# A change to a kernel

A Trainium2 kernel in raw Bass. Each change is traced through the code before it is run; then its result is given, and at the end why.

## The inputs

From the reference program:

~~~python
kernel_name = 'mk_metaformer_d1_conv_nchw512_r4_4e329b'
~~~

The reference program's inputs, by name, type and shape:

~~~text
x: float32 [4, 128, 32, 32]
L0_conv_w_scale1: float32 [32, 128, 1, 1]
L0_conv_gn1_g: float32 [32]
L0_conv_gn1_b: float32 [32]
L0_conv_w_cata: float32 [9, 32, 3, 3]
L0_conv_w_catb: float32 [9, 32, 3, 3]
L0_conv_w_catc: float32 [9, 32, 3, 3]
L0_conv_w_catd: float32 [9, 32, 3, 3]
L0_conv_w_scale2: float32 [32, 160, 1, 1]
L0_conv_gn2_g: float32 [32]
L0_conv_gn2_b: float32 [32]
L0_conv_w_scale3: float32 [128, 32, 1, 1]
L0_conv_gn3_g: float32 [128]
L0_conv_gn3_b: float32 [128]
L0_ffn_gate_w: float32 [8, 128]
L0_ffn_w1: float32 [8, 512, 128]
L0_ffn_b1: float32 [8, 512]
L0_ffn_w2: float32 [8, 128, 512]
L0_ffn_b2: float32 [8, 128]
~~~

## The kernel

This version passes the check below. Parts that the changes do not touch are left out, as marked.

~~~python
from contextlib import ExitStack
import concourse.bass as bass
import numpy as np
from concourse import mybir
from concourse.alu_op_type import AluOpType as ALU
ACT = mybir.ActivationFunctionType
F32 = mybir.dt.float32
F16 = mybir.dt.float16
I32 = mybir.dt.int32
U32 = mybir.dt.uint32
AX_X = mybir.AxisListType.X
P = 128
B, C, HH, WW = 4, 128, 32, 32
HW = HH * WW
T = B * HW
CI = 32
KK = 9
DILS = (1, 4, 8, 12)
ND = len(DILS)
PAD = max(DILS)
WP = HH + 2 * PAD
HALF = HW // 2
RH = HH // 2
PT = HW // P
TT = T // P
E, HID = 8, 512
HC = HID // P
NQ = (2 * T + E * (P - 1)) // P
LN_C_EPS, GN_EPS, LN_T_EPS = 1e-6, 1e-5, 1e-5
SX = 2.0 ** 7
SW = 2.0 ** 8
SF = 2.0 ** 12
COLS = {}
def _cols():
    at = 0
    for name, n in (("gn", 6), ("w1", CI), ("gate", E), ("wcat", KK * ND * KK), ("w2", 5 * CI),
                    ("w3", C), ("ident", P), ("avg", P), ("group", P), ("fold", 4 * KK), ("iota8", E),
                    ("iotaq", NQ), ("row1", 1)):
        COLS[name] = (at, at + n)
        at += n
    return at
NS = _cols()
WX = {"w1": (0, HID), "w2": (HID, 2 * HID), "b1": (2 * HID, 2 * HID + HC), "b2": (2 * HID + HC, 2 * HID + HC + C)}
NWX = WX["b2"][1]
# ... lines 45 to 50 left out
    def put(name, value, rows=P):
        a, b = COLS[name]
        c32[:rows, a - base:b - base] = value
# ... lines 54 to 76 left out
def build(nc, x, small, c16, experts, out):
    ctx = ExitStack()
    with ctx:
        def sb(name, shape, dt=F32):
            return ctx.enter_context(nc.sbuf_tensor(name, shape, dt))
        def sem(name):
            return ctx.enter_context(nc.semaphore(name))
        X = sb("X", [P, T])
        prm = sb("prm", [P, NS])
        k16 = sb("k16", [P, NC16], F16)
        WALL = sb("WALL", [P, E, NWX])
        SCR = sb("SCR", [P, 2 * TT * C + NWX])
        RG = sb("RG", [P, P + E])
        WC1 = sb("WC1", [P, CI])
        WCS = sb("WCS", [P, 2, KK * ND * KK], F16)
        WCB = sb("WCB", [P, KK, ND, P // 2], F16)
        W2B = sb("W2B", [P, 5, P])
        W3Z = sb("W3Z", [P, B, P])
        MV = sb("MV", [P, 4, HW])
        MSQ, VAR, LOG = MV[:, 0, :], MV[:, 1, :], MV[:, 2:4, :]
        Z = sb("Z", [P, HW])
        RX = sb("RX", [P, 2 * WP * WP])
        XD = RX[:, 0:WP * WP].rearrange("p (h w) -> p h w", w=WP)
        XP = [RX[:, (2 + i) * WP * WP // 2:(3 + i) * WP * WP // 2].bitcast(F16).rearrange("p (h w) -> p h w", w=WP)
              for i in range(2)]
        HI = [slice(0, P // 2), slice(P // 2, P)]
        LO = HI[::-1]
        XTL = RX[:, 0:TT * (C + E)].rearrange("p (t n) -> p t n", t=TT)
        st = sb("st", [P, 2, 6])
        aff = sb("aff", [P, 16])
        FE = sb("FE", [P, 2, PT * B * KK])
        mx = sb("mx", [P, ND, PT * B])
        FHL = sb("FHL", [P, ND, PT * B * KK, 2], F16)
        FT = sb("FT", [P, ND, HW], F16)
        PR = sb("PR", [P, 8, HW])
        DIRECT = MV[:, 0:2, :]
        SUM1, SUM2, RING, OWN = PR[:, 0:2, :], PR[:, 2:4, :], PR[:, 4:7, :], PR[:, 7, :]
        R3 = PR[:, 0:4, :]
        XN = PR[:, 4:8, :].rearrange("p s (i n) -> p s i n", n=C)
        XSQ = PR[:, 0:T // HW, :].rearrange("p a n -> p (a n)")
        Y2 = Z
        Y3_BANK = (0, 2, 6, 0)
        TOKEN_BANK = (5, 2, 3)
        OHR = SCR[:, 0:TT * C].bitcast(F16).rearrange("p (n r) -> p n r", r=P)
        OHQ = PR[:, :, :].rearrange("p a n -> p (a n)")[:, 0:2 * TT * NQ].bitcast(F16).rearrange(
            "p (n v q) -> p n v q", v=2, q=NQ)
        OHN = 16
        YIN = SCR[:, 0:2 * TT * C].rearrange("p (j t c) -> p j t c", j=2, c=C)
        CMB = PR[:, 0:2, :].rearrange("p s (i n) -> p s i n", n=C)
        OUT = PR[:, 2:4, :]
# ... lines 127 to 144 left out
        NR = 8
        gidx, sidx = sb("gidx", [P, NR], I32), sb("sidx", [P, NR], I32)
        WE = SCR[:, TT * C:TT * C + 4 * NWX].rearrange("p (s n) -> p s n", s=4)
        GX = PR[:, 6, :].rearrange("p (r n) -> p r n", r=NR)
        XT = MV[:, 1, 0:4 * P].rearrange("p (s n) -> p s n", s=4)
        GF = MV[:, 0, :].rearrange("p (s n) -> p s n", s=2)
        YS = PR[:, 5, :].rearrange("p (r n) -> p r n", r=NR)
        PS = ctx.enter_context(nc.psum_tensor("PS", [P, 8, 512], F32))
        xr = nc.dram_tensor("token_rows", [T, C], F32).ap()
        yr = nc.dram_tensor("expert_rows", [2 * T, C], F32).ap()
        def prm_(name):
            a, b = COLS[name]
            return prm[:, a:b]
        def k16_(name):
            a, b = C16[name]
            return k16[:, a:b]
        def bank(i, n=512):
            return PS[:, i, 0:n]
        def banks2(i):
            return PS[:, i:i + 2, :].rearrange("p a n -> p (a n)")
        def tap_view(t, d, k, r0=0, rows=HH):
            oy, ox = PAD + d * (k // 3 - 1) + r0, PAD + d * (k % 3 - 1)
            return t[:, oy:oy + rows, ox:ox + WW]
        def plane(v):
            return v.rearrange("p (h w) -> p h w", w=WW)
        small_in, c16_in = sem("small_in"), sem("c16_in")
# ... lines 171 to 173 left out
        wc_ready = sem("wc_ready")
# ... lines 175 to 213 left out
        PLAN = ("SsDssEsss", "SsDssEsss", "SsDssEsss", "SsDsPEsPP")
        NPR = ND * KK
        def of_kind(kinds, n):
            return sum(1 for m in range(n) if PLAN[m // KK][m % KK] in kinds)
        FB_BANK = (2, 3, 4)
        def product_buffer(n):
            d, kind = n // KK, PLAN[n // KK][n % KK]
            return {"S": SUM2[:, d % 2, :], "D": SUM1[:, d % 2, :], "E": OWN, "s": RING[:, of_kind("s", n) % 3, :],
                    "P": DIRECT[:, of_kind("P", n) % 2, :]}[kind]
        TOP = 4
        LOGITS_AT = (10, 10, 12, 12, 12, 12, 12, 14, 14)
        BESIDE = [[] for _ in range(2 * NPR + 2 * KK)]
        ACCUMULATE = []
# ... lines 227 to 244 left out
        ACCUMULATE = [b[1:] for beside in BESIDE for b in beside if b[0] == "accumulate"]
        def accumulated(d, what):
            return 2 + [a[0:3] for a in ACCUMULATE].index((d, what, 1))
        TLEAD, OLAG = 2, 1
        WLEAD = 2
        SLAG = 7
        ILAG = 6
        NSTEP = NQ + OLAG
        def run_steps(engine, step):
            laps = (NQ - ILAG) // NR
            for s in range(2 * NR):
                step(s // NR, s % NR)
            with engine.Fori(2, laps) as i:
                for j in range(NR):
                    step(i, j)
            for s in range(NR * laps, NSTEP):
                step(s // NR, s % NR)
        def tile(i, j, ahead=0):
            return NR * i + (j + ahead), (j + ahead) % NR, i + (j + ahead) // NR
        def exists(q):
            return not isinstance(q, int) or 0 <= q < NQ
        def part(q_slot, name):
            a, b = WX[name]
            return WE[:, q_slot % 4, a:b]
        def at_least(engine, signal, value):
            if not isinstance(value, int) or value > 0:
                engine.wait_ge(signal, value)
# ... lines 272 to 307 left out
            def chain(ins):
                steps[0] += 1
                ins.then_inc(pool_step, 1)
                pool.wait_ge(pool_step, steps[0])
# ... lines 312 to 335 left out
            def gather(q, slot, lap):
                pool.wait_ge(gidx_ready, q + 1)
                pool.sem_inc(pool_held, 1)
                nc.gpsimd.indirect_dma_start(GX[:, slot, :], None, xr, bass.IndirectOffsetOnAxis(
                    ap=gidx[:, slot:slot + 1].bitcast(U32), axis=0)).then_inc(g_in[slot], 16)
            def scatter(q, slot, lap):
                pool.wait_ge(ys_done, q + 1)
                pool.sem_inc(pool_held, 1)
                nc.gpsimd.indirect_dma_start(yr, bass.IndirectOffsetOnAxis(ap=sidx[:, slot:slot + 1].bitcast(U32), axis=0),
                                             YS[:, slot, :], None, bounds_check=2 * T - 1,
                                             oob_is_err=False).then_inc(y_out[slot], 16)
            def step(i, j):
                if exists(tile(i, j)[0]):
                    gather(*tile(i, j))
                if exists(tile(i, j, -SLAG)[0]):
                    scatter(*tile(i, j, -SLAG))
# ... lines 352 to 357 left out
            def inverse_std(out_, var, done):
                steps[0] += 1
                nc.scalar.activation(out_, var, ACT.Ln).then_inc(ln_done, 1)
                act.wait_ge(ln_done, steps[0])
                nc.scalar.activation(out_, out_, ACT.Exp, scale=-0.5).then_inc(done, 1)
# ... lines 363 to 388 left out
            def evacuate_logits(d):
                act.wait_ge(logit_done, d + 1)
                if d >= 2:
                    act.wait_ge(tlog_done, d - 1)
                for h in range(2):
                    nc.scalar.activation(LOG[:, d % 2, h * HALF:(h + 1) * HALF], PS[:, h, :],
                                         ACT.Copy, scale=1.0 / (SX * SW)).then_inc(log_done, 1)
            def exponential(d):
                act.wait_ge(fsub_done, d + 1)
                nc.scalar.activation(FE[:, d % 2, :], FE[:, d % 2, :], ACT.Exp).then_inc(fexp_done, 1)
            def evacuate_filters(d):
                act.wait_ge(ft_done, d + 1)
                nc.scalar.activation(FT[0:8 * KK, d, :], PS[0:8 * KK, 5, :].bitcast(F16), ACT.Copy).then_inc(ftc_done, 1)
# ... lines 402 to 409 left out
            def relu3(images):
                part = slice(images[0], images[-1] + 1)
                act.wait_ge(gn3v_done, images[-1] + 1)
                inverse_std(mv3[:, 5, part], mv3[:, 4, part], gn3s_done)
                act.wait_ge(gn3a_done, images[-1] + 1)
                for b in images:
                    nc.scalar.activation(R3[:, b, :], banks2(Y3_BANK[b]), ACT.Relu,
                                         bias=mv3[:, 8, b:b + 1], scale=mv3[:, 7, b:b + 1]).then_inc(r3_done, 1)
            def evacuate_tokens(b):
                for g in range(b * PT // 2, (b + 1) * PT // 2):
                    act.wait_ge(tok_done, g + 1)
                    nc.scalar.activation(XTL[:, 2 * g:2 * g + 2, :].rearrange("p a n -> p (a n)"),
                                         PS[:, TOKEN_BANK[g % 3], 0:2 * (C + E)], ACT.Copy).then_inc(tokc_done, 1)
            def token_scale(b):
                act.wait_ge(tvar_done, b + 1)
                inverse_std(gw[:, 0, b * PT:(b + 1) * PT], ts[:, 1, b * PT:(b + 1) * PT], tstd_done)
            def token_norm(b):
                act.wait_ge(taff_done, b + 1)
                for t in range(b * PT, (b + 1) * PT):
                    nc.scalar.activation(XN[:, b, t % PT, :], XTL[:, t, 0:C], ACT.Identity, bias=nb[:, t:t + 1],
                                         scale=rN[:, t:t + 1]).then_inc(xn_done, 1)
# ... lines 431 to 449 left out
            def turned(q, slot, lap):
                act.wait_ge(xt_done, q + 1)
                nc.scalar.activation(XT[:, slot % 4, :], PS[:, slot % 2, 0:P], ACT.Copy).then_inc(xtc_done, 1)
            def gelu(q, slot, lap):
                act.wait_ge(h_done, q + 1)
                for c in range(HC):
                    last = nc.scalar.activation(GF[:, slot % 2, c * P:(c + 1) * P], PS[:, 2 + slot % 2, c * P:(c + 1) * P],
                                                ACT.Gelu, bias=part(slot, "b1")[:, c:c + 1])
                last.then_inc(gelu_done, 1)
            for q in range(TLEAD):
                turned(*tile(0, q))
            def step(i, j):
                if exists(tile(i, j)[0]):
                    gelu(*tile(i, j))
                if exists(tile(i, j, TLEAD)[0]):
                    turned(*tile(i, j, TLEAD))
# ... lines 466 to 478 left out
            def chain(ins):
                steps[0] += 1
                ins.then_inc(dve_step, 1)
                dve.wait_ge(dve_step, steps[0])
# ... lines 483 to 529 left out
            def softmax_top(d):
                tl = PS[:, 5, 0:PT * B * KK].rearrange("p (g k) -> p g k", k=KK)
                fe = FE[:, d % 2, :].rearrange("p (g k) -> p g k", k=KK)
                dve.wait_ge(tlog_done, d + 1)
                chain(nc.vector.tensor_reduce(mx[:, d, :], tl, AX_X, ALU.max))
                nc.vector.tensor_tensor(fe, tl, mx[:, d, :].unsqueeze(2).to_broadcast([P, PT * B, KK]),
                                        ALU.subtract).then_inc(fsub_done, 1)
            def softmax_end(d):
                fe = FE[:, d % 2, :].rearrange("p (g k) -> p g k", k=KK)
                hi, lo = (FHL[:, d, :, v].rearrange("p (g k) -> p g k", k=KK) for v in range(2))
                dve.wait_ge(fexp_done, d + 1)
                chain(nc.vector.tensor_reduce(mx[:, d, :], fe, AX_X, ALU.add))
                chain(nc.vector.reciprocal(mx[:, d, :], mx[:, d, :]))
                chain(nc.vector.scalar_tensor_tensor(fe, fe, SF, mx[:, d, :].unsqueeze(2).to_broadcast([P, PT * B, KK]),
                                                     ALU.mult, ALU.mult))
                chain(nc.vector.tensor_copy(hi, fe))
                nc.vector.tensor_tensor(lo, fe, hi, ALU.subtract).then_inc(fhl_done, 1)
# ... lines 547 to 581 left out
            def channel_stats(b):
                dve.wait_ge(y3_done, b + 1)
                for h in range(2):
                    last = nc.vector.bn_stats(st3[:, b, h, :], bank(Y3_BANK[b] + h))
                chain(last)
                chain(nc.vector.bn_aggr(mv3[:, 0:2, b], st3[:, b, :, :].rearrange("p a b -> p (a b)")))
            def channel_squares(a, b):
                m = mv3[:, :, a:b]
                chain(nc.vector.tensor_tensor(m[:, 2, :], m[:, 0, :], m[:, 0, :], ALU.mult))
                nc.vector.tensor_tensor(m[:, 1, :], m[:, 1, :], m[:, 2, :], ALU.add).then_inc(gs_done, b - a)
            def group_norm3(a, b):
                m = mv3[:, :, a:b]
                dve.wait_ge(gm_done, b)
                chain(nc.vector.tensor_copy(m[:, 2:4, :], bank(4, 2 * (b - a)).rearrange("p (v b) -> p v b", v=2)))
                chain(nc.vector.tensor_tensor(m[:, 4, :], m[:, 2, :], m[:, 2, :], ALU.mult))
                nc.vector.scalar_tensor_tensor(m[:, 4, :], m[:, 3, :], GN_EPS, m[:, 4, :], ALU.add,
                                               ALU.subtract).then_inc(gn3v_done, b - a)
                dve.wait_ge(gn3s_done, 1 + (a > 0))
                chain(nc.vector.tensor_scalar(m[:, 7, :], m[:, 5, :], gn[:, 4:5], None, ALU.mult))
                chain(nc.vector.tensor_tensor(m[:, 8, :], m[:, 7, :], m[:, 2, :], ALU.mult))
                nc.vector.tensor_scalar(m[:, 8, :], m[:, 8, :], -1.0, gn[:, 5:6], ALU.mult,
                                        ALU.add).then_inc(gn3a_done, b - a)
            def residual(b):
                s = slice(b * HW, (b + 1) * HW)
                dve.wait_ge(r3_done, b + 1)
                nc.vector.tensor_tensor(X[:, s], X[:, s], R3[:, b, :], ALU.add).then_inc(x1_done[b], 1)
            def token_stats(b):
                for i in range(PT):
                    if i % 2 == 0:
                        dve.wait_ge(tokc_done, (b * PT + i) // 2 + 1)
                    last = nc.vector.bn_stats(st4[:, b * PT + i, :], XTL[:, b * PT + i, 0:C])
                last.then_inc(tstat_done, 1)
            for b in range(3):
                channel_stats(b)
            channel_squares(0, 3)
            group_norm3(0, 3)
            residual(0)
            channel_stats(3)
            channel_squares(3, 4)
            residual(2)
            group_norm3(3, 4)
            token_stats(0)
            residual(3)
            token_stats(1)
            token_stats(2)
            def te(v):
                return v.rearrange("p (t e) -> p t e", e=E)
            L, eq, code, oh1, oh2 = (te(g8[:, k, :]) for k in range(5))
            flat8 = g8.rearrange("p k n -> p (k n)")
            zeros, sl = g8[:, 5, :], g8[:, 0, :]
            before = flat8[:, 6 * E * TT:7 * E * TT + 1]
            def choose(a, b):
                n = b - a
                i8 = prm_("iota8").unsqueeze(1).to_broadcast([P, n, E])
                def wide(v):
                    return v[:, a:b].unsqueeze(2).to_broadcast([P, n, E])
                def largest(L, top, first, onehot):
                    chain(nc.vector.tensor_reduce(top[:, a:b], L, AX_X, ALU.max))
                    chain(nc.vector.tensor_tensor(eq[:, a:b, :], L, wide(top), ALU.is_equal))
                    chain(nc.vector.scalar_tensor_tensor(code[:, a:b, :], eq[:, a:b, :], -float(E), i8, ALU.mult, ALU.add))
                    chain(nc.vector.tensor_reduce(first[:, a:b], code[:, a:b, :], AX_X, ALU.min))
                    chain(nc.vector.tensor_tensor(onehot[:, a:b, :], code[:, a:b, :], wide(first), ALU.is_equal))
                raw = XTL[:, a:b, C:C + E]
                largest(raw, gw[:, 1, :], gw[:, 6, :], oh1)
                chain(nc.vector.scalar_tensor_tensor(L[:, a:b, :], oh1[:, a:b, :], -1e30, raw, ALU.mult, ALU.add))
                largest(L[:, a:b, :], gw[:, 5, :], gw[:, 6, :], oh2)
            nc.vector.memset(zeros, 0.0).then_inc(zeros_done, 1)
            nc.vector.memset(before[:, 0:1], 0.0).then_inc(zeros_done, 1)
            choose(0, TT - PT)
            token_stats(3)
            choose(TT - PT, TT)
            et = "p (e t) -> p t e"
            nc.vector.tensor_tensor(mask16[:, :].rearrange(et, e=E), oh1, oh2, ALU.add).then_inc(mask_done, 1)
            nc.vector.tensor_tensor(gw[:, 2, :], gw[:, 5, :], gw[:, 1, :], ALU.subtract).then_inc(gsub_done, 1)
            dve.wait_ge(rank_done, 1)
            dve.wait_ge(zeros_done, 2)
            chain(nc.vector.tensor_tensor_scan(before[:, 1:], bank(1, E * TT), zeros, 0.0, ALU.add, ALU.max))
            by_e = lambda v: v.rearrange("p (e t) -> p e t", e=E)
            begin, ends = by_e(before[:, :-1])[:, :, 0], by_e(before[:, 1:])[:, :, TT - 1]
            ntl, tend, off = (e8[:, k, :] for k in range(3))
            chain(nc.vector.scalar_tensor_tensor(e8i[:, 0, :], ends, float(P - 1), begin, ALU.add, ALU.subtract))
            chain(nc.vector.tensor_scalar(e8i[:, 1, :], e8i[:, 0, :], 7, None, ALU.arith_shift_right))
            chain(nc.vector.tensor_copy(ntl, e8i[:, 1, :]))
            chain(nc.vector.tensor_tensor_scan(tend, ntl, ntl, 0.0, ALU.add, ALU.max))
            chain(nc.vector.tensor_tensor(off, tend, ntl, ALU.subtract))
            chain(nc.vector.scalar_tensor_tensor(off, off, float(P), begin, ALU.mult, ALU.subtract))
            chain(nc.vector.tensor_tensor(sl, before[:, :-1], bank(0, E * TT), ALU.add))
            chain(nc.vector.tensor_tensor(by_e(sl), by_e(sl), off.unsqueeze(2).to_broadcast([P, E, TT]), ALU.add))
            for c, oh in enumerate((oh1, oh2)):
                chain(nc.vector.tensor_tensor(code, oh, sl.rearrange(et, e=E), ALU.mult))
                chain(nc.vector.tensor_reduce(slot[:, c * TT:(c + 1) * TT], code, AX_X, ALU.add))
            chain(nc.vector.tensor_copy(si[:, 0, :], slot[:, :]))
            chain(nc.vector.tensor_scalar(si[:, 1, :], si[:, 0, :], 7, None, ALU.arith_shift_right))
            nc.vector.tensor_scalar(si[:, 2, :], si[:, 0, :], P - 1, None, ALU.bitwise_and).then_inc(si_done, 1)
            nc.vector.tensor_copy(q16[:, :], si[:, 1, :]).then_inc(qr_done, 1)
            dve.wait_ge(si_done, 1)
            nc.vector.tensor_copy(r16[:, :], si[:, 2, :]).then_inc(qr_done, 1)
            dve.wait_ge(rows_out[0], 16)
            dve.wait_ge(qr_done, 2)
            for n0 in range(0, 2 * TT, OHN):
                s = slice(n0, n0 + OHN)
                nc.vector.tensor_tensor(OHQ[:, s, 1, :], k16_("iotaq").unsqueeze(1).to_broadcast([P, OHN, NQ]),
                                        q16[:, s].unsqueeze(2).to_broadcast([P, OHN, NQ]), ALU.is_equal).then_inc(oh_done, 1)
                nc.vector.tensor_tensor(OHR[:, s, :], k16_("iota").unsqueeze(1).to_broadcast([P, OHN, P]),
                                        r16[:, s].unsqueeze(2).to_broadcast([P, OHN, P]), ALU.is_equal).then_inc(ohr_done, 1)
            gq = ge[:, :].rearrange("p (q e) -> p q e", e=E)
            chain(nc.vector.tensor_tensor(gq, prm_("iotaq").unsqueeze(2).to_broadcast([P, NQ, E]),
                                          tend.unsqueeze(1).to_broadcast([P, NQ, E]), ALU.is_ge))
            chain(nc.vector.tensor_reduce(eid[:, :], gq, AX_X, ALU.add))
            nc.vector.tensor_scalar(eidi[:, :], eid[:, :], float(E - 1), None, ALU.min).then_inc(eid_done, 1)
            dve.wait_ge(dest_done, 1)
            chain(nc.vector.tensor_copy(dst[:, 0, :], bank(4, NQ)))
            chain(nc.vector.scalar_tensor_tensor(dst[:, 2, :], PS[:, 4, NQ:2 * NQ], float(P), dst[:, 0, :], ALU.mult, ALU.add))
            chain(nc.vector.tensor_scalar(dsti[:, 0, :], dst[:, 2, :], -1.0, 0.0, ALU.add, ALU.max))
            chain(nc.vector.tensor_scalar(dsti[:, 1, :], dsti[:, 0, :], T - 1, None, ALU.bitwise_and))
            nc.vector.tensor_copy(gidx[:, 0:ILAG], dsti[:, 1, 0:ILAG]).then_inc(gidx_ready, ILAG)
            chain(nc.vector.tensor_scalar(dst[:, 0, :], dst[:, 2, :], 1.0, 4.0 * T, ALU.is_lt, ALU.mult))
            chain(nc.vector.scalar_tensor_tensor(dsti[:, 2, :], dst[:, 2, :], -1.0, dst[:, 0, :], ALU.add, ALU.add))
            def finish(q, slot, lap):
                dve.wait_ge(y_done, q + 1)
                at_least(dve, y_out[slot], 16 * lap)
                nc.vector.tensor_copy(sidx[:, slot:slot + 1], dsti[:, 2, bass.ds(q, 1)])
                nc.vector.tensor_tensor(YS[:, slot, :], PS[:, 4 + slot % 4, 0:C], part(slot, "b2"),
                                        ALU.add).then_inc(ys_done, 1)
            def next_index(q, slot, lap):
                at_least(dve, g_in[slot], 16 * lap)
                nc.vector.tensor_copy(gidx[:, slot:slot + 1], dsti[:, 1, bass.ds(q, 1)]).then_inc(gidx_ready, 1)
            def take_expert(q, slot, lap):
                at_least(dve, ys_done, q - 3)
                e = nc.values_load(eidi[0:1, bass.ds(q, 1)], engines=(mybir.EngineType.DVE,), min_val=0, max_val=E - 1,
                                   skip_runtime_bounds_check_because="a minimum with E - 1 bounds it")
                nc.vector.tensor_copy(WE[:, slot % 4, :], WALL[:, bass.ds(e, 1), :].rearrange("p e n -> p (e n)")).then_inc(we_ready, 1)
            for w in range(2):
                dve.wait_ge(w_in[w], 16)
            dve.wait_ge(eid_done, 1)
            for q in range(WLEAD):
                take_expert(*tile(0, q))
            def step(i, j):
                if exists(tile(i, j, WLEAD)[0]):
                    take_expert(*tile(i, j, WLEAD))
                if exists(tile(i, j, ILAG)[0]):
                    next_index(*tile(i, j, ILAG))
                if exists(tile(i, j, -OLAG)[0]):
                    finish(*tile(i, j, -OLAG))
            run_steps(dve, step)
            dve.wait_ge(gexp_done, 1)
            chain(nc.vector.tensor_scalar(gw[:, 7, :], gw[:, 3, :], 1.0, None, ALU.add))
            chain(nc.vector.reciprocal(gw[:, 4, :], gw[:, 7, :]))
            nc.vector.tensor_tensor(gw[:, 8, :], gw[:, 4, :], gw[:, 3, :], ALU.mult).then_inc(gates_done, 1)
            for b in range(B + 1):
                if b < B:
                    for i in range(PT):
                        t = b * PT + i
                        dve.wait_ge(first_done, t + 1)
                        nc.vector.scalar_tensor_tensor(CMB[:, b % 2, i, :], YIN[:, 1, t, :], gw[:, 8, t:t + 1],
                                                       CMB[:, b % 2, i, :], ALU.mult, ALU.add).then_inc(comb_done, 1)
                if b >= 1:
                    c = b - 1
                    if c >= 2:
                        dve.wait_ge(out_done[c - 2], 16)
                    for h in range(2):
                        dve.wait_ge(ot_done, 2 * c + h + 1)
                        last = nc.vector.tensor_tensor(OUT[:, c % 2, h * HALF:(h + 1) * HALF], bank(2 * (c % 2) + h),
                                                       X[:, c * HW + h * HALF:c * HW + (h + 1) * HALF], ALU.add)
                    last.then_inc(fin_done, 1)
        @block.tensor
        def _(pe):
            pe.wait_ge(small_in, 16)
            nc.tensor.matmul(bank(7, CI + E), prm_("avg"), prm[:, COLS["w1"][0]:COLS["gate"][1]],
                             start=True, stop=True).then_inc(wmean_done, 1)
            def per_image(first_bank, lhs, rhs, done, wait=None):
                for h in range(2):
                    for b in range(B):
                        if wait:
                            wait(b)
                        last = nc.tensor.matmul(PS[b * CI:(b + 1) * CI, first_bank + h, :], lhs,
                                                rhs[:, b * HW + h * HALF:b * HW + (h + 1) * HALF], start=True, stop=True)
                    last.then_inc(done, 1)
            per_image(0, prm_("avg")[:, 0:CI], X, mean_done, lambda b: pe.wait_ge(x_in[b], 16))
            pe.wait_ge(wc_ready, 1)
            per_image(2, WC1[:, :], X, u_done)
            per_image(4, prm_("avg")[:, 0:CI], XSQ, msq_done, lambda b: pe.wait_ge(xsq_done, b + 1))
            def keep_busy(n, b):
                for _ in range(n):
                    nc.tensor.matmul(bank(b), k16_("ident"), k16_("sel")[:, 0:HALF], start=True, stop=True)
            def logits(d, tap):
                if tap == 0 and d >= 1:
                    pe.wait_ge(log_done, 2 * d)
                for h in range(2):
                    for i, t in enumerate(XP):
                        if d == 0 and tap == 0 and h == 0:
                            pe.wait_ge(xl_done, i + 1)
                        last = nc.tensor.matmul(PS[i * (P // 2):(i + 1) * (P // 2), h, :], WCB[:, tap, d, :],
                                                tap_view(t, DILS[d], tap, h * RH, RH), start=(tap == 0), stop=(tap == KK - 1))
                if tap == KK - 1:
                    last.then_inc(logit_done, 1)
            def turn_logits(d, i):
                if i == 0:
                    pe.wait_ge(log_done, 2 * (d + 1))
                    if d >= 1:
                        pe.wait_ge(ftc_done, d)
                last = nc.tensor.matmul(PS[:, 5, i * B * KK:(i + 1) * B * KK], LOG[:, d % 2, i * P:(i + 1) * P],
                                        prm_("fold"), start=True, stop=True)
                if i == PT - 1:
                    last.then_inc(tlog_done, 1)
            def turn_filters(d):
                pe.wait_ge(fhl_done, d + 1)
                w = 2 * B * KK
                for i in range(PT):
                    last = nc.tensor.transpose(PS[0:w, 5, i * (P // 2):(i + 1) * (P // 2)].bitcast(F16),
                                               FHL[:, d, :, :].rearrange("p a b -> p (a b)")[:, i * w:(i + 1) * w],
                                               k16_("ident"))
                last.then_inc(ft_done, 1)
            def spread(g):
                n, h = g // 2, g % 2
                d, k = n // KK, n % KK
                if k == 0 and h == 0:
                    pe.wait_ge(ftc_done, d + 1)
                if g >= 3:
                    pe.wait_ge(prod_done, g - 2)
                nc.tensor.matmul(bank(FB_BANK[g % 3]), k16_("sel")[0:8 * KK, k * P:(k + 1) * P],
                                 FT[0:8 * KK, d, h * HALF:(h + 1) * HALF], start=True, stop=True).then_inc(fb_done, 1)
            def accumulate(d, what, h, ready):
                pe.wait_ge(*ready)
                source = {"S": SUM2, "D": SUM1}[what][:, d % 2, :] if isinstance(what, str) else product_buffer(what)
                nc.tensor.matmul(bank(6 + h), W2B[:, 1 + d, :], source[:, h * HALF:(h + 1) * HALF], start=False,
                                 stop=(d, what, h, ready) in ACCUMULATE[-2:]).then_inc(acc_done, 1)
            pe.wait_ge(c16_in, 16)
            keep_busy(0, 7)
            pe.wait_ge(wcb_ready, 2 * B)
            for tap in range(KK):
                logits(0, tap)
            for i in range(PT):
                turn_logits(0, i)
            for tap in range(KK):
                logits(1, tap)
            turn_filters(0)
            pe.wait_ge(w2b_ready, 2 * B)
            pe.wait_ge(xd_done, 1)
            for h in range(2):
                last = nc.tensor.matmul(bank(6 + h), W2B[:, 0, :], tap_view(XD, 1, KK // 2, h * RH, RH),
                                        start=True, stop=False)
            last.then_inc(acc_done, 1)
            for g, beside in enumerate(BESIDE):
                if g < 2 * NPR:
                    spread(g)
                for kind, *which in beside:
                    {"logits": logits, "turn logits": turn_logits, "turn filters": turn_filters,
                     "accumulate": accumulate}[kind](*which)
            keep_busy(10, 5)
            def third_conv(b):
                if b == 0:
                    pe.wait_ge(w3z_ready, B)
                    pe.wait_ge(y2_done, 1)
                    pe.wait_ge(prod_done, 2 * NPR)
                if b == 3:
                    pe.wait_ge(r3_done, 1)
                for h in range(2):
                    last = nc.tensor.matmul(bank(Y3_BANK[b] + h), W3Z[:, b, :], Y2[:, h * HALF:(h + 1) * HALF],
                                            start=True, stop=True)
                last.then_inc(y3_done, 1)
            def group_means(a, b):
                pe.wait_ge(gs_done, b)
                nc.tensor.matmul(bank(4, 2 * (b - a)), prm_("group"), mv3[:, 0:2, a:b],
                                 start=True, stop=True).then_inc(gm_done, b - a)
            def tokens(b):
                pe.wait_ge(x1_done[b], 1)
                for g in range(b * PT // 2, (b + 1) * PT // 2):
                    if g == 1:
                        pe.wait_ge(r3_done, 2)
                    if g >= 3:
                        pe.wait_ge(tokc_done, g - 2)
                    for i in range(2):
                        t = 2 * g + i
                        last = nc.tensor.matmul(PS[:, TOKEN_BANK[g % 3], i * (C + E):(i + 1) * (C + E)],
                                                X[:, t * P:(t + 1) * P], RG[:, :], start=True, stop=True)
                    last.then_inc(tok_done, 1)
            for b in range(3):
                third_conv(b)
            group_means(0, 3)
            third_conv(3)
            tokens(0)
            group_means(3, 4)
            for b in range(1, B):
                tokens(b)
            pe.wait_ge(mask_done, 1)
            nc.tensor.matmul(bank(0, E * TT), k16_("before"), mask16[:, :], start=True, stop=True)
            nc.tensor.matmul(bank(1, E * TT), k16_("ones"), mask16[:, :], start=True, stop=True).then_inc(rank_done, 1)
            for n in range(2 * TT):
                if n % OHN == 0:
                    pe.wait_ge(ohp_done, n // OHN + 1)
                    pe.wait_ge(ohr_done, n // OHN + 1)
                pe.wait_ge(ohq_done, n + 1)
                last = nc.tensor.matmul(bank(4, 2 * NQ), OHR[:, n, :], OHQ[:, n, :, :].rearrange("p v q -> p (v q)"),
                                        start=(n == 0), stop=(n == 2 * TT - 1))
            last.then_inc(dest_done, 1)
            def turn(q, slot, lap):
                pe.wait_ge(g_in[slot], 16 * (lap + 1))
                last = nc.tensor.transpose(PS[:, slot % 2, 0:P], GX[:, slot, :], prm_("ident"))
                last.then_inc(xt_done, 1)
            def hidden(q, slot, lap):
                pe.wait_ge(we_ready, q + 1)
                pe.wait_ge(xtc_done, q + 1)
                for c in range(HC):
                    last = nc.tensor.matmul(PS[:, 2 + slot % 2, c * P:(c + 1) * P], part(slot, "w1")[:, c * P:(c + 1) * P],
                                            XT[:, slot % 4, :], start=True, stop=True)
                last.then_inc(h_done, 1)
            def output(q, slot, lap):
                pe.wait_ge(gelu_done, q + 1)
                for c in range(HC):
                    last = nc.tensor.matmul(PS[:, 4 + slot % 4, 0:C], GF[:, slot % 2, c * P:(c + 1) * P],
                                            part(slot, "w2")[:, c * C:(c + 1) * C], start=(c == 0), stop=(c == HC - 1))
                last.then_inc(y_done, 1)
            for q in range(TLEAD):
                turn(*tile(0, q))
            def step(i, j):
                if exists(tile(i, j)[0]):
                    hidden(*tile(i, j))
                if exists(tile(i, j, TLEAD)[0]):
                    turn(*tile(i, j, TLEAD))
                if exists(tile(i, j, -OLAG)[0]):
                    output(*tile(i, j, -OLAG))
            run_steps(pe, step)
            for b in range(B):
                if b >= 2:
                    pe.wait_ge(fin_done, b - 1)
                for h in range(2):
                    pe.wait_ge(comb_done, b * PT + (h + 1) * PT // 2)
                    for i in range(PT // 2):
                        last = nc.tensor.transpose(PS[:, 2 * (b % 2) + h, i * P:(i + 1) * P],
                                                   CMB[:, b % 2, h * PT // 2 + i, :], prm_("ident"))
                    last.then_inc(ot_done, 1)
def kernel(**inputs):
    import concourse.bacc as _bacc
    from concourse.bass_utils import run_bass_kernel_spmd as _run
    a = {k.replace("L0_", ""): np.asarray(v) for k, v in inputs.items()}
    rep = lambda v: np.tile(v, (B, 1))
    col = lambda v, n: np.tile(v.reshape(-1, 1), (n, 1))
    wcat = np.stack([a[f"conv_w_cat{s}"].reshape(KK, CI, KK).transpose(1, 2, 0) for s in "abcd"], 2)
    c32, c16 = shape_constants()
    small = np.concatenate([
        col(a["conv_gn1_g"], B), col(a["conv_gn1_b"], B), col(a["conv_gn2_g"], B), col(a["conv_gn2_b"], B),
        col(a["conv_gn3_g"], 1), col(a["conv_gn3_b"], 1),
        a["conv_w_scale1"].reshape(CI, C).T, a["ffn_gate_w"].T,
        rep(wcat.reshape(CI, -1)),
        rep(a["conv_w_scale2"].reshape(CI, 5, CI).transpose(2, 1, 0).reshape(CI, -1)),
        rep(a["conv_w_scale3"].reshape(C, CI).T),
        c32], 1)
    arrays = {
        "x": a["x"].reshape(B, C, HW), "small": small, "c16": c16,
        "experts": np.concatenate([
            a["ffn_w1"].transpose(2, 0, 1),
            a["ffn_w2"].reshape(E, C, HC, P).transpose(3, 0, 2, 1).reshape(P, E, HID),
            a["ffn_b1"].reshape(E, HC, P).transpose(2, 0, 1),
            np.tile(a["ffn_b2"].reshape(1, E, C), (P, 1, 1))], 2),
    }
    arrays = {k: np.ascontiguousarray(v) for k, v in arrays.items()}
    nc = _bacc.Bacc("TRN2", target_bir_lowering=False, num_devices=1)
    aps = {k: nc.dram_tensor(k, v.shape, mybir.dt.from_np(v.dtype), kind="ExternalInput").ap() for k, v in arrays.items()}
    out = nc.dram_tensor("out", [B, C, HW], F32, kind="ExternalOutput").ap()
    build(nc, out=out, **aps)
    r = _run(nc, [arrays], core_ids=[0])
    return r.results[0]["out"].reshape(B, C, HH, WW)
~~~

## The check

Each version is built for the chip and then run in the instruction-level simulator with its race detector on. The run must end, and the outputs must be finite and agree with the reference within bounds. A version can fail by a data race, a semaphore race, a deadlock, NaN or inf, wrong values, a read of memory that it has not written, or a refusal by the build. The simulator fills memory that was never written with NaN and refuses most reads of bytes that still belong to an earlier tile.

## Change 1, to the kernel above

~~~diff
--- before.py
+++ after.py
@@ -807,7 +807,7 @@
                 nc.tensor.matmul(bank(6 + h), W2B[:, 1 + d, :], source[:, h * HALF:(h + 1) * HALF], start=False,
                                  stop=(d, what, h, ready) in ACCUMULATE[-2:]).then_inc(acc_done, 1)
             pe.wait_ge(c16_in, 16)
-            keep_busy(0, 7)
+            keep_busy(14, 6)
             pe.wait_ge(wcb_ready, 2 * B)
             for tap in range(KK):
                 logits(0, tap)
@@ -828,7 +828,7 @@
                 for kind, *which in beside:
                     {"logits": logits, "turn logits": turn_logits, "turn filters": turn_filters,
                      "accumulate": accumulate}[kind](*which)
-            keep_busy(10, 5)
+            keep_busy(12, 5)
             def third_conv(b):
                 if b == 0:
                     pe.wait_ge(w3z_ready, B)
~~~

### Trace

1. The diff, in order.
 - Hunk 1: `keep_busy(0, 7)` becomes `keep_busy(14, 6)`. It touches PSUM bank 6 and reads `k16_("ident")` and `k16_("sel")[:, 0:HALF]`. No semaphore is named.
 - Hunk 2: `keep_busy(10, 5)` becomes `keep_busy(12, 5)`. It touches bank 5 and the same operands.

2. What one trip does: `nc.tensor.matmul(bank(b), k16_("ident"), k16_("sel")[:, 0:HALF], start=True, stop=True)`. The stationary operand is 128 x 128 F16 and the moving operand is 128 x 512 F16. `bank(b)` is `PS[:, b, 0:512]` in F32, 2048 bytes per partition, exactly one bank. With `n = 0` the old first call emitted nothing, so hunk 1 adds 14 real instructions. Both operand slices are the ones the old call on bank 5 already issues, and `sel` is sliced up to `KK * P` = 1152 columns by `spread`, so 512 is inside.

3. Are the operands in SBUF before the first of the 14? The line directly ahead is `pe.wait_ge(c16_in, 16)`. The load is in lines left out, but a full 16 means landed data by the Trainium skill's page on DMA, and `k16` is read elsewhere on that basis. No printed line writes `k16` later. This closes on the wait.

4. Who used bank 6 before hunk 1? The whole PE block is printed. Its earlier writes are `bank(7, CI + E)` for `wmean_done`, `per_image(0, ...)` on banks 0 and 1, `per_image(2, ...)` on 2 and 3, and `per_image(4, ...)` on 4 and 5. None reaches bank 6. Any ACT or DVE read of bank 6 at this stage would find nothing that PE produced. The vector and scalar setup lines are left out, so a use of bank 6 as scratch cannot be excluded by print, but no printed line has one. The choice of 6 also avoids bank 7, where the weight means lie and where a reader is signalled by `wmean_done`.

5. Could the filler's data survive into the sums of banks 6 and 7? The first real user of bank 6 is `nc.tensor.matmul(bank(6 + h), W2B[:, 0, :], ..., start=True, stop=False)` for h = 0. It covers all 128 partitions and 512 columns. The skill's PSUM page says that a first matmul clears the written bits of the bank over the quadrants written and overwrites, and that PSUM writes of matmuls land in issue order. The 14 fillers come earlier on the same queue, so the sum starts from the overwritten values. Later `accumulate` calls use `start=False` on top of that. Bank 7 is untouched by the filler.

6. Is a group open in bank 6 while the fillers run? At this point no `start=True, stop=False` has been issued; the logits groups begin afterwards on banks 0 and 1. Each filler opens and closes its own group. Trips 1, 7 and 14 are identical writes by one engine.

7. Do semaphore counts shift? `keep_busy` has no `then_inc`, so `logit_done`, `acc_done`, `fb_done` and the rest keep their values. `pe.wait_ge(wcb_ready, 2 * B)` follows; of PE's signals its producers need `wmean_done`, which is issued before the fillers. The extra wait on time forms no cycle.

8. Hunk 2, bank 5 before the call. The printed readers are `softmax_top(d)` on DVE and `evacuate_filters(d)` on ACT. Last trip, d = 3: DVE's reads precede `fsub_done`, then `fexp_done`, `fhl_done`, which `turn_filters(3)` awaits. ACT reads bank 5 and increments `ftc_done` to 4. `spread(54)` has n = 27, d = 3, k = 0, h = 0 and executes `pe.wait_ge(ftc_done, 4)`. That precedes `keep_busy`, so both readers are finished whether 10 or 12 are issued.

9. Hunk 2, bank 5 after the call. `group_means` writes bank 4, and `tokens(0)` at g = 0 writes `TOKEN_BANK[0]` = 5 with `start=True`, columns 0 to 271. ACT reads it only after `tok_done`. The two additional writes precede that on PE, in issue order. `third_conv` uses banks 0, 2, 6, 0, disjoint from 5.

10. Neighbour conflict: while the 14 fillers write bank 6, other engines may be reading the mean, convolution and square results in banks 0 to 5 and weight means in 7. A collision needs the same bank, and bank 6 is alone.

11. Weighing: the riskiest new access is the 14 writes to bank 6, closed by the absence of earlier PE data there together with the later `start=True` over the entire bank on the same queue. The remaining doubt is a left-out scratch use of bank 6. The second hunk is covered by `ftc_done` at 4. The forecast is that the version passes.

Verdict before the run: it passes the check (chance of passing: 96 in 100).

### Result

The version passed the check.

## Why change 1 passed

A near version failed with a data race:

~~~text
PsumBankConflict: PSUM bank conflict (core 0): PE WRITE(PS) and the earlier DVE READ(PS) both use PSUM bank 7, partitions 0-31, and nothing orders them: the earlier instruction is DVE instruction #3 and engine PE is only synchronized with DVE instructions through #2.
Prior Instruction I-1126 : DVE TensorTensor out=[dt.float32@RG_set+128:[[136, 128], [1, 8]]] in=[dt.float32@prm_set+38:[[1158, 128], [1, 8]], dt.float32@PS_set+3616:[[4096, 128], [1, 8]]] op=AluOpType.subtract  update:S[wc_ready]++1
[cut]
~~~

From that version to this one:

~~~diff
--- before.py
+++ after.py
@@ -808,5 +808,5 @@
                                  stop=(d, what, h, ready) in ACCUMULATE[-2:]).then_inc(acc_done, 1)
             pe.wait_ge(c16_in, 16)
-            keep_busy(28, 7)
+            keep_busy(14, 6)
             pe.wait_ge(wcb_ready, 2 * B)
             for tap in range(KK):
~~~

The 14 fillers run straight after `pe.wait_ge(c16_in, 16)`, while readers of the setup results may still be busy. They therefore need a bank with no pending reader. `keep_busy(14, 6)` picks bank 6. The printed earlier PE writes go to bank 7 (`bank(7, CI + E)`) and banks 0 to 5 (`per_image`), so bank 6 holds no result to read.

The near version ran `keep_busy(28, 7)`. Its message names a DVE read of `PS_set+3616`, which is 7 x 512 + 32: the gate columns of the weight means in bank 7. That read increments `wc_ready` and is DVE instruction #3, while PE is synchronized only through #2. `pe.wait_ge(wc_ready, 1)` therefore does not cover it. The cut message does not show the PE instruction, but the `keep_busy` line is the only one that differs, and the later matmuls into bank 7 are the same in the version that passed, so the writers are the fillers.

The rule, from the message and the skill's PSUM page, is that two engines' accesses to one bank and quadrant must be ordered, reads included. The filler data in bank 6 does no harm, because the first sum there uses `start=True, stop=False` over the full bank, later on the same queue. Bank 7 is first reused by that same pair of matmuls, behind the waits on `wcb_ready`, `w2b_ready` and `xd_done`. In the passing kernel before the change, `keep_busy(0, 7)` emitted nothing.

On a chip. No chip run of this version is shown, and a pass in the simulator leaves that open.

The trace in hindsight. The forecast was right. Steps 4 and 10 decided it: bank 6 carries no earlier PE result, and bank 7 still has a reader. Step 9 is false in "`third_conv` uses banks 0, 2, 6, 0": with `bank(Y3_BANK[b] + h)` it writes banks 0 and 1, 2 and 3, 6 and 7, then 0 and 1. Bank 5 is still untouched, so the finding stands. Step 7 rested on left-out lines for what the producers of `wcb_ready` need. Step 4 left open a scratch use of bank 6 in left-out lines; the simulator run reported no such conflict. The trace did not work out that the wait on `wc_ready` at 1 misses the DVE reader of the gate columns in bank 7; the near version's message shows it.

To carry over. When filler matmuls are added or moved to another PSUM bank, list every engine still reading that bank and check that PE has waited on the last of those reads, because a wait on a count of 1 may cover only an earlier reader.
